# Position of the first layer norm's scaling within the Scalar engine's software-pipelined attention loop

A Trainium2 kernel in raw Bass, reviewed for correctness before it was run.

## The reference

~~~python
import numpy as np
import jax
import jax.numpy as jnp
def _softmax(x, axis=-1):
    return jax.nn.softmax(x, axis=axis)
def _gelu(x):
    return jax.nn.gelu(x, approximate=True)
def _silu(x):
    return jax.nn.silu(x)
def _sigmoid(x):
    return jax.nn.sigmoid(x)
def _layernorm(x, axis=-1, eps=1e-05):
    m = jnp.mean(x, axis=axis, keepdims=True)
    v = jnp.var(x, axis=axis, keepdims=True)
    return (x - m) / jnp.sqrt(v + eps)
def _scatter_add(tgt, idx, src, axis=0):
    return tgt.at[idx].add(src)
def _segment_sum(src, seg, n):
    return jax.ops.segment_sum(src, seg, n)
kernel_name = 'mk_flamingo_gated_d1_seqx_r4_a8939d'
def setup_inputs(seed: int=0):
    np.random.seed(seed)
    _w = jnp.asarray
    def _rec_inputs():
        import jax
        import jax.numpy as jnp
        _rk = jax.random.key(seed)
        x = 7.22e-05 + 1 * jax.random.normal(jax.random.fold_in(_rk, 1), (16, 128, 256), jnp.float32)
        _lenS = 128 - jax.random.randint(jax.random.fold_in(_rk, 7), (16,), 0, max(1, 128 // 4) + 1, jnp.int32)
        _lenS2 = 128 - jax.random.randint(jax.random.fold_in(_rk, 8), (16,), 0, max(1, 128 // 4) + 1, jnp.int32)
        _ctx_768P = jax.random.normal(jax.random.fold_in(_rk, 11), (16, 16, 192), jnp.float32)
        _ctx_768c = jax.random.dirichlet(jax.random.fold_in(_rk, 511), 0.3 * jnp.ones((16,), jnp.float32), (16, 128))
        _ctx_768t = jnp.einsum('bsk,bkd->bsd', _ctx_768c, _ctx_768P)
        _ctx_768t = _ctx_768t * jax.lax.rsqrt(jnp.mean(jnp.square(_ctx_768t)) + 1e-12) * 0.953939
        ctx_768 = 2.09791e-05 + 1.00001 * (_ctx_768t + 0.3 * jax.random.normal(jax.random.fold_in(_rk, 611), (16, 128, 192), jnp.float32))
        _validS = jnp.arange(128)[None, :] < _lenS[:, None]
        _validS2 = jnp.arange(128)[None, :] < _lenS2[:, None]
        _causal = jnp.tril(jnp.ones((128, 128), dtype=bool))
        mask_BxS_bk0 = jnp.logical_not(jnp.broadcast_to(_validS[:, :], (16, 128)))
        _g = jax.random.normal(jax.random.fold_in(_rk, 9001), (2, 1), jnp.float32)
        _g = jnp.sign(_g) * jnp.maximum(jnp.abs(_g), 1.0) + (_g == 0) * 1.0
        g_xattn = _g[0]
        g_ffn = _g[1]
        return (x, ctx_768, mask_BxS_bk0, g_xattn, g_ffn)
    x, ctx_768, mask_BxS_bk0, g_xattn, g_ffn = _rec_inputs()
    def _L0_xattn_setup():
        import jax, jax.numpy as jnp
        import numpy as np
        NUM_HEADS = 16
        key = jax.random.key(seed)
        k1, k2, k3, k4, k5 = jax.random.split(key, 5)
        B, N, C = (4, 512, 256)
        N2, Cy = (256, 192)
        x = jax.random.normal(k1, (B, N, C), dtype=jnp.float32)
        y = jax.random.normal(k2, (B, N2, Cy), dtype=jnp.float32)
        pad_mask = jax.random.randint(k3, (B, N), 0, 2).astype(jnp.bool_)
        Wq = jax.random.normal(k4, (C, C), dtype=jnp.float32) * C ** (-0.5)
        Wkv = jax.random.normal(k5, (2 * C, Cy), dtype=jnp.float32) * Cy ** (-0.5)
        return {'x': x, 'y': y, 'pad_mask': pad_mask, 'Wq': Wq, 'Wkv': Wkv}
    _L0_xattn_all = _L0_xattn_setup()
    _L0_xattn_in = {k: v for k, v in _L0_xattn_all.items() if k in ('Wq', 'Wkv')}
    del _L0_xattn_all
    def _L0_ffn_setup():
        import jax, jax.numpy as jnp
        import numpy as np
        E = 8
        TOPK = 2
        H = 256
        I = 256
        ISH = I * 2
        B, S = (2, 256)
        key = jax.random.key(seed)
        ks = jax.random.split(key, 7)
        s = 0.02
        return {'hidden_states': jax.random.normal(ks[0], (B, S, H), jnp.float32), 'w_router': jax.random.normal(ks[1], (H, E), jnp.float32) * s, 'fc1_w': jax.random.normal(ks[2], (E, H, 2 * I), jnp.float32) * s, 'fc2_w': jax.random.normal(ks[3], (E, I, H), jnp.float32) * s, 'gate_w': jax.random.normal(ks[4], (H, ISH), jnp.float32) * s, 'up_w': jax.random.normal(ks[5], (H, ISH), jnp.float32) * s, 'down_w': jax.random.normal(ks[6], (ISH, H), jnp.float32) * s}
    _L0_ffn_all = _L0_ffn_setup()
    _L0_ffn_in = {k: v for k, v in _L0_ffn_all.items() if k in ('w_router', 'fc1_w', 'fc2_w', 'gate_w', 'up_w', 'down_w')}
    del _L0_ffn_all
    return {'x': x, 'ctx_768': ctx_768, 'mask_BxS_bk0': mask_BxS_bk0, 'g_xattn': g_xattn, 'g_ffn': g_ffn, 'L0_xattn_Wq': _L0_xattn_in['Wq'], 'L0_xattn_Wkv': _L0_xattn_in['Wkv'], 'L0_ffn_w_router': _L0_ffn_in['w_router'], 'L0_ffn_fc1_w': _L0_ffn_in['fc1_w'], 'L0_ffn_fc2_w': _L0_ffn_in['fc2_w'], 'L0_ffn_gate_w': _L0_ffn_in['gate_w'], 'L0_ffn_up_w': _L0_ffn_in['up_w'], 'L0_ffn_down_w': _L0_ffn_in['down_w']}
def reference(x, ctx_768, mask_BxS_bk0, g_xattn, g_ffn, L0_xattn_Wq, L0_xattn_Wkv, L0_ffn_w_router, L0_ffn_fc1_w, L0_ffn_fc2_w, L0_ffn_gate_w, L0_ffn_up_w, L0_ffn_down_w):
    import jax
    import jax.numpy as jnp
    def _L0_xattn_ref(x, y, pad_mask, Wq, Wkv):
        import jax, jax.numpy as jnp
        import numpy as np
        NUM_HEADS = 16
        B, N, C = x.shape
        N2 = y.shape[1]
        H = NUM_HEADS
        d = C // H
        scale = d ** (-0.5)
        q = (x @ Wq.T).reshape(B, N, H, d).transpose(0, 2, 1, 3)
        kv = (y @ Wkv.T).reshape(B, N2, 2, H, d).transpose(2, 0, 3, 1, 4)
        k, v = (kv[0], kv[1])
        attn = jnp.einsum('bhnd,bhmd->bhnm', q * scale, k)
        attn = jnp.where(pad_mask[:, None, :, None], attn, jnp.float32(-1000000000.0))
        attn = jax.nn.softmax(attn, axis=-1)
        out = jnp.einsum('bhnm,bhmd->bhnd', attn, v)
        return out.transpose(0, 2, 1, 3).reshape(B, N, C)
    def _L0_ffn_ref(hidden_states, w_router, fc1_w, fc2_w, gate_w, up_w, down_w):
        import jax, jax.numpy as jnp
        import numpy as np
        E = 8
        TOPK = 2
        H = 256
        I = 256
        ISH = I * 2
        B, S = (2, 256)
        orig_shape = hidden_states.shape
        x = hidden_states.reshape(-1, orig_shape[-1])
        logits = x @ w_router
        top_logits, top_idx = jax.lax.top_k(logits, TOPK)
        scores = jax.nn.softmax(top_logits, axis=-1)
        flat_idx = top_idx.reshape(-1)
        sorted_idx = jnp.argsort(flat_idx)
        permuted = x[sorted_idx // TOPK]
        eid = flat_idx[sorted_idx]
        out_perm = jnp.zeros((permuted.shape[0], orig_shape[-1]), x.dtype)
        for e in range(E):
            m = (eid == e).astype(x.dtype)[:, None]
            h1 = permuted * m @ fc1_w[e]
            proj, gate = jnp.split(h1, 2, axis=-1)
            out_perm = out_perm + jax.nn.silu(proj) * gate @ fc2_w[e]
        unperm = jnp.zeros_like(out_perm).at[sorted_idx].set(out_perm)
        moe_out = (unperm.reshape(-1, TOPK, orig_shape[-1]) * scores[:, :, None]).sum(axis=1)
        moe_out = moe_out.reshape(orig_shape)
        shared = jax.nn.silu(hidden_states @ gate_w) * (hidden_states @ up_w) @ down_w
        return moe_out + shared
    x = x + jnp.tanh(g_xattn[0]) * _L0_xattn_ref(_layernorm(x, axis=-1), ctx_768, mask_BxS_bk0, L0_xattn_Wq, L0_xattn_Wkv)
    x = x + jnp.tanh(g_ffn[0]) * _L0_ffn_ref(_layernorm(x, axis=-1), L0_ffn_w_router, L0_ffn_fc1_w, L0_ffn_fc2_w, L0_ffn_gate_w, L0_ffn_up_w, L0_ffn_down_w)
    return x
_drawn_inputs = setup_inputs
def setup_inputs(seed=0):
    import zlib
    import numpy as np
    out = dict(_drawn_inputs(seed))
    spreads = {}
    factors = {'L0_ffn_w_router': 6.186,
     'L0_ffn_fc1_w': 5.336,
     'L0_ffn_fc2_w': 5.33,
     'L0_ffn_gate_w': 2.735,
     'L0_ffn_up_w': 2.711,
     'L0_ffn_down_w': 2.695}
    for name, (base, spread) in spreads.items():
        noise = np.random.default_rng([zlib.crc32(name.encode()), seed]).standard_normal(out[name].shape)
        drawn = base * np.exp(spread * noise) if base else spread * noise
        out[name] = jnp.asarray(drawn.astype(out[name].dtype))
    for name, factor in factors.items():
        out[name] = (out[name] * factor).astype(out[name].dtype)
    return out
~~~

## The kernel before

This version passed the check below.

Parts that the change does not touch are left out, as marked.

~~~python
from contextlib import ExitStack
import numpy as np
import concourse.bass as bass
from concourse import mybir
ALU = mybir.AluOpType
ACT = mybir.ActivationFunctionType
F32 = mybir.dt.float32
F32R = mybir.dt.float32r
BF16 = mybir.dt.bfloat16
I32 = mybir.dt.int32
U32 = mybir.dt.uint32
U8 = mybir.dt.uint8
AX_X = mybir.AxisListType.X
P = 128
HEADS = 16
HD = 16
PIECES = 6
VW = 32
NV = 8
K_ROWS = [(0, 0), (0, 1), (0, 2), (1, 3), (1, 4), (2, 5)]
Q_ROWS = [(0, 0), (0, 3), (0, 5), (1, 1), (1, 4), (2, 2)]
TURN = 8
CLAMPED = "the tables are clamped to this range on the chip"
HEAD = 5
EPS = 1e-5
TWO_ONES = float(np.array([0x3F803F80], np.uint32).view(np.float32)[0])
# ... lines 27 to 36 left out
def build_program(nc, x, ctx_t, mask, gates, wq, wk, wv, w_router, fc1, fc2, gate_w, up_w, down_w, out):
    T, D = x.shape
    B = T // P
    G = B // 2
    TG = 2 * P
    HK = P // 2
    E = w_router.shape[2]
    FI = fc1.shape[2] // 2
    ISH = gate_w.shape[2]
    R = T + P
    NULL_ROW = E * R
    NT = (2 * T + E * (P - 1)) // P
    NW = -(-NT // 8)
    ROW = D + 2
    CH = 4
    NCH = B // CH
    NJ = ISH // P
    xs = nc.dram_tensor("dispatched", (NULL_ROW + P, ROW), F32, kind="Internal").ap()
    ys = nc.dram_tensor("expert_rows", (2 * T, D), F32, kind="Internal").ap()
# ... lines 56 to 58 left out
    with ExitStack() as es:
        start = {}
        def sb(name, shape, dt=F32):
            start[name] = (nc.sbuf_base + 31) // 32 * 32
            return es.enter_context(nc.sbuf_tensor(name, shape, dt))
        def over(name, place, shape, words=0):
            return nc.alloc_sbuf_tensor_at(name, shape, F32R, offset=start[place] + 4 * words)
        def sem(name):
            return es.enter_context(nc.semaphore(name))
# ... lines 68 to 207 left out
        ps = es.enter_context(nc.psum_tensor("ps", [P, 8, 512], F32))
# ... lines 209 to 234 left out
        S = {n: sem(n) for n in names}
# ... lines 236 to 295 left out
        def _(sp):
# ... lines 297 to 307 left out
            def stack_k(g, piece):
                sp.wait_ge(k_ok[piece], g + 1)
                for p, row in K_ROWS:
                    if p == piece and not (g >= 2 and p == 0):
                        sp.dma_start(k_st[row:PIECES * HD:PIECES, g % 2].rearrange("p h t -> p (h t)"),
                                     k_pc[:, p, :]).then_inc(kst[g % 2], 16)
# ... lines 314 to 340 left out
            for s in range(2, G + 3):
                if live(s - 3):
                    max_rows(s - 3, 0)
                if live(s - 2) and s > 2:
                    stack_q(s - 2, 0)
                    stack_q(s - 2, 1)
# ... lines 347 to 394 left out
        def _(pool):
# ... lines 396 to 416 left out
            nc.gpsimd.memset(zrow[:, :], 0.0).then_inc(zero_row_ok, 1)
            pool.wait_ge(zero_row_ok, 1)
            nc.gpsimd.dma_start(xs[NULL_ROW:NULL_ROW + P, :], zrow[:, :]).then_inc(scat[1], 16)
            def power1(b0, b1, count):
                pool.wait_ge(ln1_var, count)
                nc.gpsimd.tensor_tensor(rs1[:, b0:b1], ve1[:, b0:b1], mhalf[:, b0:b1], ALU.pow).then_inc(rs1_ok, 1)
            def power2(g, j):
                pool.wait_ge(ln2_var[j], g + 1)
                nc.gpsimd.tensor_tensor(rs2[:, g % 2, j:j + 1], ve2[:, g % 2, j:j + 1], mhalf[:, 0:1],
                                        ALU.pow).then_inc(rs2_ok[j], 1)
            def dispatch(g, first, last):
                u = g // 2 if g < 6 else g - 3
                if g == units[u][0] and first == 0:
                    pool.wait_ge(slots_ok, u + 1)
                    pool.wait_ge(w_ok, u + 1)
                    pool.wait_ge(dup_ok[0], units[u][-1] + 1)
                    pool.wait_ge(dup_ok[1], units[u][-1] + 1)
                for m in range(first, last):
                    nc.gpsimd.indirect_dma_start(
                        xs, bass.IndirectOffsetOnAxis(slot_u[:, g, m:m + 1], 0), rows_of[g][:, m, :], None,
                        bounds_check=NULL_ROW + P - 1, oob_is_err=False).then_inc(scat[u == 1], 16)
            def stack_k_high(g):
                pool.wait_ge(k_ok[0], g + 1)
                for j in range(2):
                    for h in range(2):
                        pool.wait_ge(st_done[j][h], g - 1)
                for p, row in K_ROWS:
                    if p == 0:
                        nc.gpsimd.dma_start(k_st[row:PIECES * HD:PIECES, g % 2].rearrange("p h t -> p (h t)"),
                                            k_pc[:, p, :]).then_inc(khi[g % 2], 16)
            power1(0, 2, 1)
            power1(2, 4, 2)
            pool.wait_ge(rs1_ok, 2)
            nc.gpsimd.memset(k_f[PIECES * HD:PIECES * HD + 3, :], TWO_ONES).then_inc(kones_ok, 1)
            pool.wait_ge(kones_ok, 1)
            power1(4, B, 3)
            for s in range(2, G + 2):
                early = 2 if s % 2 else 1
                if live(s - 3):
                    power2(s - 3, 0)
                if live(s - 6):
                    dispatch(s - 6, 0, early)
                if live(s - 3):
                    power2(s - 3, 1)
                if live(s - 6):
                    dispatch(s - 6, early, 2 * early)
                if live(s):
                    stack_k_high(s)
                if live(s - 6):
                    dispatch(s - 6, 2 * early, 4)
            dispatch(G - 4, 0, 1)
            power2(G - 1, 0)
            dispatch(G - 4, 1, 4)
            power2(G - 1, 1)
            dispatch(G - 3, 0, 4)
            dispatch(G - 2, 0, 4)
            dispatch(G - 1, 0, 4)
            def low_half(low, w, high):
                nc.gpsimd.tensor_tensor(low, w, high.bitcast(F32), ALU.subtract).then_inc(low_ok, 1)
            def scatter(t):
                r = t.c % 4
                tiles = held(pool, t.n(1))
                pool.wait_ge(pool_link, 5)
                pool.wait_ge(y_ok, tiles)
                pool.wait_ge(dst_ok, tiles)
                nc.gpsimd.indirect_dma_start(
                    ys, bass.IndirectOffsetOnAxis(dst_u[:, r:r + 1], 0), y_out[:, r, :], None,
                    bounds_check=2 * T - 1, oob_is_err=False).then_inc(ysc[r], 16)
                if isinstance(t.i, int) and t.c in (1, 3):
                    c = 2 + t.c // 2
                    tokens = slice(CH * P * c, CH * P * (c + 1))
                    pool.wait_ge(high_ok, c + 2)
                    low_half(xt_lo[:, :, tokens], xt_all[:, :, tokens], xt_hi[:, 2 * c - 4:2 * c - 2, :])
            for n, (low, w, high) in enumerate(((gate_lo, gate_s, gate_hi), (up_lo, up_s, up_hi),
                                                (down_lo, down_s, down_hi))):
                pool.wait_ge(gu_done, NJ)
                pool.wait_ge(f2lo_ok, E)
                if n == 2:
                    pool.wait_ge(down_done, 2 * CH)
                pool.wait_ge(high_ok, n + 1)
                low_half(low[:, :, :], w[:, :, :], high[:, :, :])
            expert_steps(pool, scatter)
        @block.scalar
        def _(sa):
            sa.dma_start(wk_s[:, :, :, :], wk).then_inc(wk_in, 16)
            sa.dma_start(wq_s[:, :, :, :], wq).then_inc(wq_in, 16)
            def load_experts(e):
                sa.dma_start(fc1_s[:, 2 * e:2 * e + 2, :], fc1[:, 2 * e:2 * e + 2, :]).then_inc(fc1_in, 16)
                sa.dma_start(fc2_s[:, 2 * e:2 * e + 2, :], fc2[:, 2 * e:2 * e + 2, :]).then_inc(fc2_in, 16)
            def norm1(g):
                sa.wait_ge(nm_ok, min(g + 1, 3))
                if g:
                    sa.wait_ge(xnt_done, g)
                for j in range(2):
                    b = 2 * g + j
                    nc.scalar.activation(xn[:, j, :], x_all[:, b, :], ACT.Identity, bias=nm1[:, b:b + 1],
                                         scale=rm1[:, b:b + 1]).then_inc(xn_ok, 1)
            def first(g, done, taken, out, ready, whole=ps_kq):
                sa.wait_ge(done, g + 1)
                if g:
                    sa.wait_ge(taken[(g - 1) % 2], copied(taken, g - 1))
                if taken is kst and g >= 3:
                    sa.wait_ge(khi[(g - 1) % 2], 48 * ((g - 1) // 2))
                nc.scalar.activation(out[:, 0, :], whole, ACT.Copy).then_inc(ready, 1)
            def second(g, rest_ok, rest, out, ready):
                sa.wait_ge(rest_ok, g + 1)
                nc.scalar.activation(out[:, 1, :], rest, ACT.Copy).then_inc(ready, 1)
            def normed_t(g):
                sa.wait_ge(xnt_done, g + 1)
                if g:
                    sa.wait_ge(q_done, g)
                nc.scalar.activation(xn_t[:, :, :], ps_v.rearrange("p (k t) -> p k t", k=2),
                                     ACT.Copy).then_inc(xnt_ok, 1)
            def values_in(g):
                sa.wait_ge(v_done, g + 1)
                if g == 0:
                    sa.wait_ge(v_ones_ok, 1)
                    sa.wait_ge(tanh_ok, 1)
                if g >= 2:
                    sa.wait_ge(pv_done[0][1], g - 1)
                    sa.wait_ge(pv_done[1][1], g - 1)
                dst = v_s[:, g % 2].rearrange("p j (h e) -> p j h e", e=VW)[:, :, :, 0:HD]
                nc.scalar.activation(dst, ps_v.rearrange("p (j h e) -> p j h e", j=2, h=HEADS), ACT.Copy,
                                     scale=tg[:, 0:1]).then_inc(v_ok, 1)
            def max_t(g, j):
                sa.wait_ge(maxt_done[j], g + 1)
                if g:
                    sa.wait_ge(rows_in[j], 16 * g)
                nc.scalar.activation(mx_t[:, j, :], ps_m, ACT.Copy).then_inc(maxt_ok[j], 1)
            def exp(g, j, h):
                sa.wait_ge(st_done[j][h], g + 1)
                if g:
                    sa.wait_ge(pv_done[j][h], g)
                nc.scalar.activation(probs[:, 2 * j + h], ps_t, ACT.Exp, scale=HD ** -0.5
                                     ).then_inc(probs_ok[j][h], 1)
            def heads_out(g, j):
                sa.wait_ge(pv_done[j][1], g + 1)
                if j:
                    sa.wait_ge(ot_done[0], g + 1)
                elif g:
                    sa.wait_ge(ot_done[1], g)
                nc.scalar.activation(ot_s[:, :], ps_o, ACT.Copy).then_inc(ot_ok[j], 1)
            def second_row(g, j):
                sa.wait_ge(xn2_ok[j], g + 1)
                nc.scalar.activation(rows_of[g][:, 2 * j + 1, 0:D], rows_of[g][:, 2 * j, 0:D],
                                     ACT.Copy).then_inc(dup_ok[j], 1)
            def tokens_t(g):
                sa.wait_ge(x2t_done, g + 1)
                nc.scalar.activation(xt_all[:, :, TG * g:TG * g + TG], ps_x, ACT.Copy).then_inc(xt_ok, 1)
            def second_score(g):
                if g not in ended:
                    return
                n = 2 * len(units[ended[g]])
                sa.wait_ge(dif_ok, ended[g] + 1)
                nc.scalar.activation(ex[:, 0:n, :], dif[:, 0:n, :], ACT.Exp).then_inc(ex_ok, 1)
            def high_of_fc1(e):
                sa.wait_ge(fc1_in, 16 * E)
                nc.scalar.activation(fc1_hi[:, 2 * e:2 * e + 2, :], fc1_s[:, 2 * e:2 * e + 2, :],
                                     ACT.Copy).then_inc(fhi_ok, 1)
            def tanh_0(j):
                sa.wait_ge(g0_done, j + 1)
                if j:
                    sa.wait_ge(hid0_ok, j)
                else:
                    sa.wait_ge(s_done[0][0], G)
                nc.scalar.activation(sig_a[:, :], ps[:, BANKS_0[0], :], ACT.Tanh, scale=0.5).then_inc(sig_ok, 1)
            sa.wait_ge(gates_done, 1)
            nc.scalar.activation(tg[:, :], ps_c[:, 0:2], ACT.Tanh).then_inc(tanh_ok, 1)
            norm1(0)
            normed_t(0)
            norm1(1)
            first(0, k_done, kst, k_pc, k_ok[0])
            second(0, kr_ok, k_rest, k_pc, k_ok[1])
            first(0, q_done, qst, q_pc, q_ok[0], ps_q0)
            second(0, qr_ok, q_rest, q_pc, q_ok[1])
            sa.wait_ge(q_ok[0], 1)
            for p, row in Q_ROWS:
                if p == 0:
                    sa.dma_start(q_st[row:PIECES * HD:PIECES, 0].rearrange("p h t -> p (h t)"),
                                 q_pc[:, p, :]).then_inc(qst[0], 16)
            values_in(0)
            normed_t(1)
            for s in range(2, G + 2):
                if live(s - 4):
                    exp(s - 4, 1, 1)
                if live(s - 5):
                    tokens_t(s - 5)
                if live(s - 2) and s > 2:
                    first(s - 2, q_done, qst, q_pc, q_ok[0])
                if live(s - 3):
                    max_t(s - 3, 0)
                if live(s - 2) and s > 2:
                    values_in(s - 2)
                    second(s - 2, qr_ok, q_rest, q_pc, q_ok[1])
                if live(s - 5):
                    second_row(s - 5, 0)
                if live(s - 1) and s > 2:
                    normed_t(s - 1)
                if live(s - 4):
                    heads_out(s - 4, 1)
                if live(s - 3):
                    exp(s - 3, 0, 0)
                    max_t(s - 3, 1)
                if live(s - 1):
                    first(s - 1, k_done, kst, k_pc, k_ok[0])
                if live(s):
                    norm1(s)
                if live(s - 3):
                    exp(s - 3, 0, 1)
                if s == G + 1:
                    tanh_0(0)
                if live(s - 1):
                    second(s - 1, kr_ok, k_rest, k_pc, k_ok[1])
                if live(s - 3):
                    heads_out(s - 3, 0)
                    exp(s - 3, 1, 0)
                if live(s - 5):
                    second_score(s - 5)
                    second_row(s - 5, 1)
                if live(s - 2):
                    load_experts(s - 2)
                if s in (2, 3, 4):
                    to, of = ((gate_s, gate_w), (up_s, up_w), (down_s, down_w))[s - 2]
                    sa.dma_start(to[:, :, :], of).then_inc(ffn_in, 16)
            def high_of_fc2(e):
                sa.wait_ge(fc2_in, 16 * E)
                nc.scalar.activation(fc2_hi[:, 2 * e:2 * e + 2, :], fc2_s[:, 2 * e:2 * e + 2, :],
                                     ACT.Copy).then_inc(f2hi_ok, 1)
            def gate_silu(c, j, bank):
                sa.wait_ge(gu_done, (c - 1) * NJ + j + 1)
                if c == 1 and j < 2:
                    sa.wait_ge(scat[1], ALL_1)
                else:
                    sa.wait_ge(hid_ok, (c - 1) * NJ + j - 1)
                nc.scalar.activation(sil_sh[:, j % 2], ps[:, bank, :], ACT.Silu).then_inc(sil_ok, 1)
            def high_half(out, w):
                nc.scalar.activation(out, w, ACT.Copy).then_inc(high_ok, 1)
            g = G - 1
            exp(g - 1, 1, 1)
            tokens_t(g - 2)
            max_t(g, 0)
            second_row(g - 2, 0)
            heads_out(g - 1, 1)
            tanh_0(1)
            max_t(g, 1)
            exp(g, 0, 0)
            second_row(g - 2, 1)
            exp(g, 0, 1)
            second_score(g - 2)
            heads_out(g, 0)
            tanh_0(2)
            exp(g, 1, 0)
            tokens_t(g - 1)
            exp(g, 1, 1)
            heads_out(g, 1)
            second_row(g - 1, 0)
            second_row(g - 1, 1)
            high_of_fc1(0)
            high_of_fc1(1)
            tanh_0(3)
            second_score(g - 1)
            tokens_t(g)
            second_row(g, 0)
            second_row(g, 1)
            high_of_fc1(2)
            second_score(g)
            gate_silu(1, 0, BANKS_1[0][0])
            for e in range(3, 6):
                high_of_fc1(e)
            gate_silu(1, 1, BANKS_1[1][0])
            for e in range(6, E):
                high_of_fc1(e)
            for e in range(E):
                high_of_fc2(e)
            sa.wait_ge(scat[0], ALL_0)
            sa.wait_ge(scat[1], ALL_1)
            sa.wait_ge(down_done, CH)
            high_half(gate_hi[:, :, :], gate_s[:, :, :])
            gate_silu(1, 2, BANKS_1[0][0])
            high_half(up_hi[:, :, :], up_s[:, :, :])
            gate_silu(1, 3, BANKS_1[1][0])
            high_half(down_hi[:, :, :], down_s[:, :, :])
            def rows_in_halves(t, d):
                par = (t.c + d) % 2
                sa.wait_ge(xst_done, t.n(d + 1))
                if t.since(2 - d):
                    sa.wait_ge(h_done, t.n(d - 1))
                nc.scalar.activation(xs_hi[:, par],
                                     ps[:, par, 0:2 * P].rearrange("p (k t) -> p k t", k=2),
                                     ACT.Copy).then_inc(xst_ok, 1)
            def expert_silu(t, d):
                par = (t.c + d) % 2
                sa.wait_ge(h_done, t.n(d + 1))
                if t.since(2 - d):
                    sa.wait_ge(act_ok, t.n(d - 1))
                nc.scalar.activation(sil[:, par], ps[:, 2 + par, 0:FI], ACT.Silu).then_inc(silm_ok, 1)
            def expert_y(t, d):
                r = (t.c + d) % 4
                sa.wait_ge(y_done, t.n(d + 1))
                if t.since(4 - d):
                    sa.wait_ge(ysc[r], t.laps(d))
                nc.scalar.activation(y_out[:, r, :], ps[:, 5 + r % 2, 0:D], ACT.Copy,
                                     scale=wt[:, r:r + 1]).then_inc(y_ok, 1)
            def step(t):
                if t.c + 2 < NT:
                    rows_in_halves(t, 2)
                if t.c + 1 < NT:
                    expert_silu(t, 1)
                if t.since(1):
                    expert_y(t, -1)
                if isinstance(t.i, int) and t.c in (0, 2):
                    c = 2 + t.c // 2
                    high_half(xt_hi[:, 2 * c - 4:2 * c - 2, :], xt_all[:, :, CH * P * c:CH * P * (c + 1)])
            rows_in_halves(Tile(0, 0), 0)
            rows_in_halves(Tile(0, 0), 1)
            expert_silu(Tile(0, 0), 0)
            expert_steps(sa, step)
            gate_silu(2, 0, 1)
            expert_y(Tile(0, NT), -1)
            for c in range(2, NCH):
                for j in range(NJ):
                    if (c, j) != (2, 0):
                        gate_silu(c, j, (j + 1) % 2)
                    sa.wait_ge(prod_ok, (c - 2) * NJ + j + 1)
                    if j == 0:
                        sa.wait_ge(down_done, c * CH)
                    nc.scalar.activation(hid_hi[:, j, :], sil_sh[:, j % 2], ACT.Copy).then_inc(hhi_ok, 1)
            for t in range(1, CH, 2):
                sa.wait_ge(base_ok, B - CH + t + 1)
                sa.dma_start(out_view[:, B - CH + t, :], x_all[:, B - CH + t, :]).then_inc(out_done, 16)
        @block.vector
        def _(ve):
            links = [0]
            def link(ins):
                links[0] += 1
                ins.then_inc(dve_link, 1)
                ve.wait_ge(dve_link, links[0])
            def relink():
                if links[0]:
                    ve.wait_ge(dve_link, links[0])
                    ve.sem_clear(dve_link)
                    links[0] = 0
            nc.vector.memset(ones_r[:, :], 1.0).then_inc(const_ok, 1)
            nc.vector.memset(ones_b[:, :], 1.0).then_inc(const_ok, 1)
            nc.vector.memset(cum[:, :], 0.0).then_inc(cum_ok, 1)
            def stats(b0, b1):
                for b in range(b0, b1):
                    nc.vector.bn_stats(st1[:, b, :], x_all[:, b, :]).then_inc(dve_link, 1)
                links[0] += b1 - b0
                ve.wait_ge(dve_link, links[0])
                for b in range(b0, b1):
                    nc.vector.bn_aggr(mv1[:, b, :], st1[:, b, :]).then_inc(dve_link, 1)
                links[0] += b1 - b0
                ve.wait_ge(dve_link, links[0])
                nc.vector.tensor_scalar(ve1[:, b0:b1], mv1[:, b0:b1, 1], EPS, None, ALU.add).then_inc(ln1_var, 1)
            def first_norm(b0, b1, count):
                ve.wait_ge(rs1_ok, count)
                link(nc.vector.tensor_tensor(rm1[:, b0:b1], rs1[:, b0:b1], mask_f[:, b0:b1], ALU.mult))
                nc.vector.scalar_tensor_tensor(nm1[:, b0:b1], mv1[:, b0:b1, 0], -1.0, rm1[:, b0:b1],
                                               ALU.mult, ALU.mult).then_inc(nm_ok, 1)
            def gated_0(j):
                ve.wait_ge(sig_ok, j + 1)
                nc.vector.scalar_tensor_tensor(sig_a[:, :], sig_a[:, :], 1.0, ps[:, BANKS_0[0], :], ALU.add, ALU.mult
                                               ).then_inc(sig_taken, 1)
            def times_0(j):
                ve.wait_ge(sig_taken, j + 1)
                ve.wait_ge(u0_done, j + 1)
                nc.vector.scalar_tensor_tensor(hid_a[:, j, :], sig_a[:, :], 0.5, ps[:, BANKS_0[1], :],
                                               ALU.mult, ALU.mult).then_inc(hid0_ok, 1)
            def rest(g, whole, high, low, last, out, ready):
                ve.wait_ge(high, g + 1)
                if g:
                    ve.wait_ge(last, g)
                nc.vector.tensor_tensor(out, whole, low[:, 0, :], ALU.subtract).then_inc(ready, 1)
            def third(g, taken, rest, second, out, ready):
                ve.wait_ge(second, g + 1)
                if g:
                    ve.wait_ge(taken[(g - 1) % 2], copied(taken, g - 1))
                nc.vector.tensor_tensor(out[:, 2, :], rest, out[:, 1, :], ALU.subtract).then_inc(ready, 1)
            def maxima(g, j, h):
                ve.wait_ge(s_done[j][h], g + 1)
                if g:
                    ve.wait_ge(pieces_ok[j], g)
                nc.vector.reduce_max(mx[:, j, 8 * h:8 * h + 8], ps_s, AX_X).then_inc(max_ok[j][h], 1)
            def pieces(g, j):
                ve.wait_ge(max_ok[j][0], g + 1)
                ve.wait_ge(max_ok[j][1], g + 1)
                if g:
                    ve.wait_ge(maxt_done[j], g)
                link(nc.vector.tensor_scalar(mx_pc[:, j, 0, :], mx[:, j, :], -1.0, None, ALU.mult))
                link(nc.vector.scalar_tensor_tensor(mx_rest[:, :], mx[:, j, :], -1.0, mx_pc[:, j, 0, :],
                                                    ALU.mult, ALU.subtract))
                link(nc.vector.tensor_copy(mx_pc[:, j, 1, :], mx_rest[:, :]))
                nc.vector.tensor_tensor(mx_pc[:, j, 2, :], mx_rest[:, :], mx_pc[:, j, 1, :],
                                        ALU.subtract).then_inc(pieces_ok[j], 1)
            atts = [att[:, :], att_1[:, :]]
            def attended(g, j):
                ve.wait_ge(ot_done[j], g + 1)
                o = ps_o.rearrange("p (h e) -> p h e", e=VW)
                link(nc.vector.reciprocal(rsum[:, :], o[:, :, HD]))
                nc.vector.tensor_tensor(atts[j].rearrange("p (h e) -> p h e", e=HD), o[:, :, 0:HD],
                                        rsum[:, :].unsqueeze(2).broadcast_to([P, HEADS, HD]),
                                        ALU.mult).then_inc(o_read[j], 1)
            def residual(g, j):
                ve.wait_ge(o_read[j], g + 1)
                xb = x_all[:, 2 * g + j, :]
# ... lines 823 to 1153 left out
        def _(pe):
# ... lines 1155 to 1314 left out
            def shared_0(n):
# ... lines 1316 to 1321 left out
                elif n % 4 == 0:
                    pe.wait_ge(sig_taken, j)
                elif n % 4 == 2 and j:
                    pe.wait_ge(hid0_ok, j)
                last = nc.tensor.matmul(ps[:, BANKS_0[up], :], (gate_s, up_s)[up][:, k, P * j:P * j + P],
# ... lines 1327 to 1488 left out
            def products(out, high, low, x_high, x_low, first, last):
                for n, (a, b) in enumerate(((high, x_high), (high, x_low), (low, x_high))):
                    ins = nc.tensor.matmul(out, a, b, start=first and n == 0, stop=last and n == 2)
                return ins
            def gate_up(c, j):
# ... lines 1494 to 1574 left out
def kernel(x, ctx_768, mask_BxS_bk0, g_xattn, g_ffn, L0_xattn_Wq, L0_xattn_Wkv, L0_ffn_w_router,
# ... lines 1576 to 1608 left out
    args = [nc.dram_tensor(n, a.shape, mybir.dt.from_np(a.dtype), kind="ExternalInput").ap()
            for n, a in arrays.items()]
    out = nc.dram_tensor("out", (batch * seq, d), F32, kind="ExternalOutput").ap()
# ... lines 1612 to 1615 left out
~~~

## The change

The Scalar engine runs an eight-group software pipeline in which each trip interleaves PSUM evacuations, exponentials and the normalisation of the next group's tokens. From the fourth group on, the change issues `norm1(s)` right after the transposed tokens and the attention output are evacuated, ahead of `exp(s - 3, 0, 0)`, the row-maximum copy and the key copy. The normalised rows are then ready earlier for the Tensor engine's transposes, and the Scalar engine does useful work where it might wait for scores. The first trip keeps the old place, since there the layer-norm statistics are still arriving.

~~~diff
--- before.py
+++ after.py
@@ -613,14 +613,16 @@
                 if live(s - 1) and s > 2:
                     normed_t(s - 1)
                 if live(s - 4):
                     heads_out(s - 4, 1)
+                if live(s) and s > 2:
+                    norm1(s)
                 if live(s - 3):
                     exp(s - 3, 0, 0)
                     max_t(s - 3, 1)
                 if live(s - 1):
                     first(s - 1, k_done, kst, k_pc, k_ok[0])
-                if live(s):
+                if s == 2:
                     norm1(s)
                 if live(s - 3):
                     exp(s - 3, 0, 1)
                 if s == G + 1:
~~~

## The check

The check is the build for the chip, then a run in the instruction-level simulator with its race detector on. The run must end, and the outputs must be finite and agree with the reference within bounds. The ways it can end:

A. it passes
B. a data race: two accesses to the same memory (SBUF, PSUM or DRAM) that nothing orders, a PSUM bank conflict among them
C. a semaphore race: a wait that different increments can meet, or an increment or clear that is not ordered with a wait and can change what the wait sees
D. deadlock or hang: instructions wait on each other for ever, whether the build finds the cycle, the simulator stops, or the run times out
E. NaN or inf turns up in an output or on the way
F. wrong values: finite, but they differ from the reference by more than the check allows
G. a read of memory that was never written or still holds another tile's data, or an access out of bounds
H. the build refuses the kernel: no space, an operand or instruction that the hardware rules do not allow, or a check of the builder such as low-precision accumulation
I. the chip stops the program with an error

## The review, before the run

**Call count.** B = 16 gives G = 8, and the loop is `range(2, G + 2)`. `norm1(0)` and `norm1(1)` stand before it. At s = 2 only `if s == 2:` fires. At s = 3 to 7 only `if live(s) and s > 2:` fires. At s = 8 and 9 neither does, taking `live` as 0 <= g < G, as its uses suggest. Each group is normalised once and in order, so `xn_ok` still ends at 16 with the same meaning for each value.

**Deadlock.** This is the main risk when an instruction moves up an in-order queue. `norm1(s)` has two waits.
- `sa.wait_ge(xnt_done, g)` needs s. In the same trip `normed_t(s - 1)` has already passed `sa.wait_ge(xnt_done, g + 1)` with g = s - 1, the same value. Its guard `live(s - 1) and s > 2` holds whenever the new guard holds.
- `sa.wait_ge(nm_ok, min(g + 1, 3))` needs 3 for every s >= 3. `norm1(2)`, in the trip s = 2, already waited for 3.

So the moved code never blocks. All other Scalar waits keep their relative order, and `xn_ok` can only rise sooner. No new cycle can form.

**`xn` reuse.** It is one pair of slots, `xn[:, j, :]`. The writer is `norm1`; the reader is the transpose on the Tensor engine. Overwriting group s - 1 requires its transposes to be done, which is `xnt_done >= s`, still waited on before the write.

**`x_all`, `rm1`, `nm1`.** `nm_ok` = 3 follows the statistics over all rows, so the loads and scales are complete. The in-place residual write to row 2g + j depends, through attention, on that group's own normalisation. Reading earlier only widens the distance.

**Lost implied ordering.** This place deserves the least trust, because the Tensor engine's body is not shown. Previously a wait for `xn_ok >= 2(s+1)` also implied that `exp(s-3,0,0)`, `max_t(s-3,1)` and the key `first(s-1, ...)` had finished. A Tensor wait could have leaned on that to reuse `ps_t`, `ps_m` or `ps_kq`.

The natural consumer is the transpose of group s into `ps_v`. That bank last held the values of group s - 1, read by `values_in(s - 1)`, which runs in trip s + 1. In the old order, too, `norm1(s)` preceded that read, so `xn_ok` never protected the bank. The transpose must already be ordered after `values_in(s - 1)`, presumably by `v_ok`. That Scalar instruction comes after everything in trip s, including the three operations jumped over. From the transpose onward the old implication therefore survives by a stronger route.

Only a Tensor instruction between an early `xn_ok` wait and that transpose could lose an edge. The evacuations also have their own signals: `probs_ok`, `maxt_ok`, `k_ok`.

**Same-engine neighbours.** Just before the new position, `normed_t` writes `xn_t` and `heads_out` writes `ot_s`. Just after it, `exp` writes `probs` and `max_t` writes `mx_t`. None takes `norm1`'s output as an operand. The Trainium skill's PSUM page states that the ScalarE queue is strict FIFO, so successive `xn_ok` increments keep their order.

**PSUM and DMA.** `norm1` reads and writes SBUF only, so it adds no bank access. The Scalar-queue DMAs (`load_experts`, the gate, up and down loads) stay at the end of the trip, after both the old and new positions. The key staging waits on `kst` and `khi` inside `first` are unchanged.

**Build and numerics.** No new tensor, shape, dtype or semaphore appears. The arithmetic is the same Identity activation on the same operands, so results and finiteness should not move.

Chances: A 93%, B 3%, C 1%, D 1%, E 0.3%, F 0.7%, G 0.5%, H 0.4%, I 0.1%.

Forecast: A.

## The result

The version passed the check. It also gave the right result on a Trainium2 chip.

## An earlier try

An earlier version of this change deadlocked:

~~~text
DeadlockException: Deadlock detected!
simulate(): machine quiescent with 21 timeline(s) still parked — deadlock:
  core 0 I-1005: parked on SemWait { wait: SyncWait { sync_type: semaphore, id: 122, ant_name: Some("nm_ok"), wait_mode: sem_ge_imm, wait_value: Some(3), wait_reg: None }, receive_overhead_ns: 4 }
  core 0 I-106: parked on SemWait { wait: SyncWait { sync_type: semaphore, id: 130, ant_name: Some("k1_ok"), wait_mode: sem_ge_imm, wait_value: Some(2), wait_reg: None }, receive_overhead_ns: 0 }
  core 0 I-1755: parked on SemWait { wait: SyncWait { sync_type: semaphore, id: 130, ant_name: Some("k1_ok"), wait_mode: sem_ge_imm, wait_value: Some(2), wait_reg: None }, receive_overhead_ns: 11 }
  core 0 I-3124: parked on DeviceAcquire { device: Engine { engine: PE, component: WAIT_STAGE }, role: OTHER, parts: DeviceParts { mask: 65535, mode: 0 } }
  core 0 I-3124: parked on SemWait { wait: SyncWait { sync_type: semaphore, id: 148, ant_name: Some("max_ok00"), wait_mode: sem_ge_imm, wait_value: Some(1), wait_reg: None }, receive_overhead_ns: 29 }
[cut]
~~~

From that version to this one:

~~~diff
--- before.py
+++ after.py
@@ -608,25 +608,27 @@
                 if live(s - 2) and s > 2:
                     values_in(s - 2)
                     second(s - 2, qr_ok, q_rest, q_pc, q_ok[1])
                 if live(s - 5):
                     second_row(s - 5, 0)
                 if live(s - 1) and s > 2:
                     normed_t(s - 1)
                 if live(s - 4):
                     heads_out(s - 4, 1)
-                if live(s):
+                if live(s) and s > 2:
                     norm1(s)
                 if live(s - 3):
                     exp(s - 3, 0, 0)
                     max_t(s - 3, 1)
                 if live(s - 1):
                     first(s - 1, k_done, kst, k_pc, k_ok[0])
+                if s == 2:
+                    norm1(s)
                 if live(s - 3):
                     exp(s - 3, 0, 1)
                 if s == G + 1:
                     tanh_0(0)
                 if live(s - 1):
                     second(s - 1, kr_ok, k_rest, k_pc, k_ok[1])
                 if live(s - 3):
                     heads_out(s - 3, 0)
                     exp(s - 3, 1, 0)
~~~

## Which parts matter

Each of these was run through the same check:

- the change without its part at lines 617 to 617 (from `if live(s - 3):`) of the kernel before: deadlocked ("DeadlockException: Deadlock detected! / simulate(): machine quiescent with 20 timeline(s) still parked — deadlock: /   core 0 I-1061: parked on SemWait { wait: SyncWait { sync_type: semaphore, id: 124, ant_name: Some("xnt_done"), wait_mode: sem_ge_imm, wait_value: Some(4), wait_reg: None }, receive_overhead_ns: 4 }")
- the change without its part at lines 622 to 622 (from `if live(s):`) of the kernel before: failed with a data race ("RaceCondition: Single-core race (core 0) / WRITE(work) without proper synchronization with prior op WRITE(work) which is Activation instruction #30, but this WRITE is only synchronized with Activation instructions through #29. / Prior Instruction I-1030 : ACT Activation wait:S[xnt_done]>=3 out=[dt.float32@work_set:[[3616, 128], [1, 256]]] in=[dt.float32@x_all_set+1536:[[4096, 128], [1, 256]], dt.float32@nm1_set+6:[[16, 128], [1, 1]], dt.float32@rm1_set+6:[[16, 128], [1, 1]], 0] func=ActivationFunctionType.Identity  update:S[xn_ok]++1")

## Why

**The two waits of `norm1`.** The Scalar engine takes its instructions in order, so a moved instruction can stop everything behind it. `norm1(s)` carries two waits, and for s = 3 to 7 both are already met at the new place.

- `sa.wait_ge(xnt_done, g)` asks for s. In the same trip `normed_t(s - 1)` stands above it and waits with `sa.wait_ge(xnt_done, g + 1)`, which is also s.
- `sa.wait_ge(nm_ok, min(g + 1, 3))` asks for 3. `norm1(2)` in trip s = 2 asked for 3 already, and nothing shown clears `nm_ok`.

**Why trip 2 keeps the old place.** The earlier try moved `norm1(s)` in every trip and deadlocked. In its trip s = 2 the Scalar order was `norm1(2)`, then `first(1, k_done, ...)`. The waiter, I-1005, is parked on `nm_ok` at 3. Only `norm1` is shown waiting on that semaphore, and `norm1(2)` is the first call to ask for 3.

Behind it stands the holder of the second key increment, `first(1, ...)`. Two other instructions are parked on `k1_ok` at 2; the lines that name it are left out, and it is taken here to be `k_ok[0]`, which `first` raises. On the Vector engine, `rest` for group 1 waits with `ve.wait_ge(high, g + 1)`, which is 2.

The third `nm_ok` increment comes from the Vector engine's `first_norm`. If that call stands behind `rest` for group 1, the circle closes: Scalar waits for Vector's norm factors, and Vector waits for Scalar's key copy. That Vector order is inferred, since those lines are left out. The cure is shown: keeping `norm1(2)` after `first(1, ...)` lets the run end.

**One call per group.** The two guards split the trips: `if s == 2:` takes trip 2, and `if live(s) and s > 2:` takes 3 to 7. With the second place left as `if live(s):`, trip 3 issues `norm1(3)` twice, and the check reports a race.

The prior write, I-1030, reads `x_all_set+1536` and waits for `xnt_done` at 3. Since 1536 / 256 = 6, this is row 6, so g = 3 and j = 0. The later write is most likely the second `norm1(3)`: its wait for 3 was already met and orders nothing after the first copy.

With the first place left out, groups 3 to 7 are never normalised, so `xn_ok` stops at 6. The instruction parked on `xnt_done` at 4 fits `normed_t(3)` in trip 4, waiting for transposes that never get their rows.

**Reuse of `xn`.** The race message shows that the race detector does not take program order on the Scalar engine as an ordering of two writes. In the accepted version, `norm1(s)` writes over group s - 1 only after `xnt_done` reaches s. Those transposes must have followed the earlier write through `xn_ok`. `normed_t(s - 1)`, above it in the queue, waits for the same value, so without the `xnt_done` wait in `norm1` that order would rest on `normed_t` alone (not run).

**What stays open.** The Tensor engine's waits are left out, so the code shown does not tell which edges replace the old implication that `xn_ok` came after three other Scalar operations. The pass shows only that none was missed in this run. Whether the move saves time is not shown.

## On a chip

The result states that this version also gave the right values on a Trainium2 chip, so correctness there rests on that run. The code adds no new PSUM access, because `norm1` reads and writes SBUF only. Nothing shown tells whether the chip ran faster.

## The review in hindsight

The forecast was right. The deciding step was to take the two waits of `norm1` one at a time and find, for each, an earlier Scalar wait for the same value: `normed_t(s - 1)` for `xnt_done`, and `norm1(2)` for `nm_ok`. That is the distinction between this version and the earlier try, where `norm1(2)` itself moved up and had no such predecessor for `nm_ok`.

The split of the guards was also counted trip by trip, which rules out both the double issue and the missing issue seen in the runs with a part left out.

One thing was left thin. The review used `norm1(2)` as the safe predecessor without asking what it would hold up if it moved too. The shown lines `ve.wait_ge(high, g + 1)` and `first(s - 1, k_done, kst, k_pc, k_ok[0])` already suggested a circle through the Vector engine. The conclusion did not depend on it.

The place it trusted least, the lost implied order into the Tensor engine, was a fair suspicion. It stayed an argument with "presumably by `v_ok`", because those lines are left out.

## What to carry to other kernels

When an instruction moves up in an in-order engine queue, list every semaphore wait it carries and look for an earlier wait on the same engine for at least the same value. Where one exists and nothing clears the semaphore in between, that wait is already met; where none exists, as in a first trip, look at what now stands behind it and who needs that. Check also which orderings other engines drew from the old place of its increment.
When a call is split between two places by guards, count the calls for each trip: one too many became a race on the buffer, and one too few a deadlock. Check that two writes to the same memory from the Scalar engine have a wait or an explicit drain that orders them, because the race detector did not accept program order alone here.
